# A change to a kernel

A Trainium2 kernel in raw Bass. Each change is traced through the code before it is run; then its result is given, and at the end why.

## The inputs

The reference program's inputs, by name, type and shape:

~~~text
L0_attn_hidden_states: float32 [4, 1024, 256]
L0_attn_Wqa: float32 [256, 192]
L0_attn_Wqb: float32 [192, 2048]
L0_attn_Wkva: float32 [256, 128]
L0_attn_Wkvb: float32 [64, 3072]
L0_attn_Wo: float32 [2048, 256]
L0_ffn_gate_w: float32 [16, 256]
L0_ffn_w_gate_up: float32 [16, 256, 352]
L0_ffn_w_down: float32 [16, 176, 256]
L0_ffn_shared_gate_up: float32 [256, 704]
L0_ffn_shared_down: float32 [352, 256]
~~~

## The kernel

This version passes the check below. Parts that the changes do not touch are left out, as marked.

~~~python
from collections import namedtuple
from contextlib import ExitStack
import numpy as np
import concourse.bass as bass
from concourse import mybir
ALU = mybir.AluOpType
ACT = mybir.ActivationFunctionType
AX_X = mybir.AxisListType.X
F32, F16, BF16 = mybir.dt.float32, mybir.dt.float16, mybir.dt.bfloat16
I32, U32 = mybir.dt.int32, mybir.dt.uint32
ds = bass.ds
P = 128
B, S, D = 4, 1024, 256
H, QL, NOPE, ROPE, VD = 16, 192, 64, 64, 128
C = 64
HD = NOPE + ROPE
TB = S // P
NT = B * TB
KD = D // P
NQ = H * HD
E, I_E, TOPK = 16, 176, 2
SI = 2 * I_E
# ... lines 23 to 32 left out
GROUP = [8, 4, 2, 2, 1, 1, 1, 1]
UNITS = [H // g for g in GROUP]
# ... lines 35 to 47 left out
def units(t):
    return UNITS[t % TB]
def unit_of(t, u):
    return UB * (t // TB) + UPRE[t % TB] + u
def shares_rope(n):
# ... lines 53 to 60 stand in the diff
          "half_hi": (5, 2), "other_hi": (1, 2), "out": (5, 2), "down": (7, 2)}
THIRD = {**MIDDLE, "lat": (0, 2), "pe0": (1, 1), "pe1": (1, 3), "q0": (2, 1), "q1": (2, 3)}
SECOND = {"lat": (0, 3), "pe0": (1, 1), "half_lo": (1, 1), "pe1": (1, 3), "gate": (2, 0), "up": (2, 1), "out": (2, 2), "q0": (2, 3), "q1": (3, 1),
          "rope_sum": (3, 0), "half": (3, 0), "half_hi": (3, 1), "rope_hi": (3, 2), "rope_lo": (3, 3), "down": (4, 0), "up_hi": (2, 1), "other_hi": (1, 0)}
FIRST_TILE = {"gate": (0, 0), "up": (0, 1), "pe0": (0, 2), "pe1": (0, 3), "lat": (1, 0), "q0": (1, 1), "q1": (1, 2), "out": (1, 3),
# ... lines 66 to 71 stand in the diff
    if not has(tile):
        return False
    return (k, sub) == (None, None) if not has(t) else places_in(t)[name] == (k, sub)
OPENING = [("lat", 0), ("pe0", 0), ("pe1", 0), ("lat", 1), ("pe0", 1), ("pe1", 1), ("q0", 0), ("q0", 1), ("q1", 0), ("q1", 1)]
OPENING_HI = [("lat", 0), ("lat", 1), ("q0", 0), ("q1", 0), ("q0", 1), ("q1", 1)]
# ... lines 77 to 79 left out
        jobs = [(name, tile) for name, tile in (("lat", t + 2), ("pe0", t + 2), ("pe1", t + 2), ("q0", t + 2), ("q1", t + 2),
                                                ("gate", t - 2), ("up", t - 2), ("out", t - 1), ("down", t - 2)) if has(tile)]
        order += sorted(jobs, key=lambda job: places_in(t)[job[0]]) if has(t) else jobs
    return {job: k for k, job in enumerate(order)}
JOB = side_jobs()
def first_use(name, n):
    return divmod(OPENING.index((name, n)), 4)
def hi_count(name, n):
    return OPENING_HI.index((name, n)) + 1 if n < 2 else 3 * n + 1 + ("lat", "q0", "q1").index(name)
# ... lines 89 to 92 left out
A_Q, A_PE, A_KV, A_O, A_SG, A_SD, A_R, A_GU, A_D = range(9)
# ... lines 94 to 103 left out
def build(nc, x, wqaT, wqb_peT, wqb_nopeT, wkva, wkT, wvT, wo, gateT, wgu, wd, wsg, wsd,
# ... lines 105 to 107 left out
    with ctx:
        def sb(name, shape, dt):
            return ctx.enter_context(nc.sbuf_tensor(name, shape, dt))
        def sem(name):
            return ctx.enter_context(nc.semaphore(name))
# ... lines 113 to 136 left out
        amax = sb("amax", [P, 9], F32)
        amax_all = sb("amax_all", [P, 9], F32)
        winv = sb("winv", [P, 9], F32)
# ... lines 140 to 147 stand in the diff
        x_sb = sb("x_sb", [P, XS, D], F32)
# ... lines 149 to 162 left out
        k0T = sb("k0T", [P, 2, P], F16)
# ... lines 164 to 170 stand in the diff
        o_sb = sb("o_sb", [P, 512], F32)
# ... lines 172 to 180 left out
        den = sb("den", [P, D], F32)
# ... lines 182 to 192 left out
        s_ps = ctx.enter_context(nc.psum_tensor("s_ps", [P, 4, 512], F32))
        t_ps = ctx.enter_context(nc.psum_tensor("t_ps", [P, 2, 512], F32))
        of_ps = ctx.enter_context(nc.psum_tensor("of_ps", [P, 2, 512], F32))
        o_ps, f_ps = of_ps[:, 0, :], of_ps[:, 1, :]
        tt = [t_ps[:, g, :].bitcast(F16) for g in range(2)]
# ... lines 198 to 206 stand in the diff
                   m_xT m_xTs m_gu m_gate m_q m_hid m_hi m_lo m_hT m_hTs m_down m_y
# ... lines 208 to 221 left out
        first_free = [sem(f"first_free{k}") for k in range(4)]
# ... lines 223 to 232 left out
        r_nopeT, at = cut(ga, at, H // 2, QL)
        r_wkT, at = cut(ga, at, H // 2, 2 * C)
        r_qb, at = cut(ga, at, 2, H * C)
        r_wvT, at = cut(ga, at, H, C)
        r_wsd, at = cut(ga, at, 3, D)
        r_kv, at = cut(ga, at, KD, 2 * C)
        r_wo, at = cut(gb, 0, H, D)
        r_out, at = cut(gb, at, H // 2, D)
        r_wsg, at = cut(gb, at, KD, 2 * SI)
        r_wr, at = cut(gb, at, KD, E)
        QLB = QL - P
        BLOCKS = [(c, m) for c in (2, 3, 0, 1) for m in range(KD)]
        SPLITS = [
# ... lines 246 to 264 left out
        GU_PIECES, D_PIECES = KD * E * 2 * I_E // PIECE, 2 * E * D // PIECE
# ... lines 266 to 298 left out
        w_d, os_at = carve(os_mem, os_at, (NT, E), F32)
# ... lines 300 to 317 left out
        w_k = xn[:, 2 * NT:4 * NT].rearrange("p (t k) -> p t k", k=TOPK)
# ... lines 319 to 323 left out
        def q_latent(n, a, g):
            return early_qs[n][:, g, a, :, 0:NOPE] if n < 2 else qs[:, a, 8 * g:8 * g + 8, 0:NOPE]
        def q_rope(n, a):
            return early_qs[n][:, :, a, :, NOPE:HD] if n < 2 else qs[:, a, :, NOPE:HD]
        def rope_heads(n):
            heads = pe_of(n)[:, 0:H, :]
# ... lines 330 to 339 stand in the diff
            return (first_xT_in[n], 16) if n < 3 else (s.xT_in, 16 * (n - 2))
        def released(name, n):
            if n < 2:
                use, k = first_use(name, n)
                return first_free[k], use + 1
            return s.side_free, JOB[name, n] + 1
        def own_wait(eng):
            eng.sem_inc(s.passed, 1)
        block = ctx.enter_context(nc.Block())
        @block.sync
        def _(sp):
            def load(dst, src, done):
# ... lines 352 to 358 stand in the diff
                             (dest_f[:, :], tok_ids), (cos_sb[:, :, :], cos_t), (sin_sb[:, :, :], sin_t)):
                load(dst, src, s.c_in)
            def store_dense(q):
                sp.wait_ge(s.dense_done, q + 1)
                sp.dma_start(dense[q * P:(q + 1) * P, :], den[:, :]).then_inc(stored[q % 2], 16)
# ... lines 364 to 370 left out
            def turn_x(m):
                sp.wait_ge(s.ln1_done, 2 * (m + 1))
                if has(m - 3):
                    sp.wait_ge(s.side_made, JOB["q1", m - 3] + 1)
# ... lines 375 to 420 left out
            def section(t):
                n, p, q, m = t + 2, t - 1, t - 2, t + 4
                i = t % TB if has(t) else None
                if has(q) and i == 0:
                    turn_hidden(q)
                if has(p) and i == 1:
                    turn_output(p, 1)
                    load_residual(p)
                elif has(p):
                    load_residual(p)
                    turn_output(p, 1)
                if has(m - 1) and i == 1:
                    turn_x(m - 1)
                if has(m + 1):
                    load_x(m + 1)
                if has(q) and i != 0:
                    turn_hidden(q)
                if i == 1:
                    turn_output(t, 0)
                if has(n) and i == 1:
                    turn_keys(n)
                    turn_queries(n)
                if i in (0, 2, 3):
                    turn_output(t, 0)
                if has(n) and i in (0, 2, 3):
                    turn_keys(n)
                    turn_queries(n)
                if has(p):
                    turn_x2(p)
                if has(m) and i != 0:
                    turn_x(m)
                if has(t) and i >= 4:
                    turn_output(t, 0)
                if has(q) and q < NT - 1 and (i is None or i >= 4):
                    store_dense(q)
                if i == TB - 1 and has(t + 1):
                    turn_keys(t + 1)
                    turn_first_keys(t + 1)
                if has(n) and i >= 4:
                    if n % TB > 0:
                        turn_keys(n)
                    turn_queries(n)
                if has(q) and i is not None and i < 4:
                    store_dense(q)
            turn_x(0)
# ... lines 466 to 471 stand in the diff
                    turn_half_queries(n, g)
# ... lines 473 to 475 left out
            for t in range(NT):
                section(t)
# ... lines 478 to 569 left out
        def norm(eng, n, p, between=None):
# ... lines 571 to 593 left out
            eng.sem_inc(s.normed, 1)
# ... lines 595 to 597 left out
        def _(pe_):
            def mm(o, a, b, start, stop):
                return pe_.matmul(o, a, b, start=start, stop=stop)
# ... lines 601 to 603 left out
            def busy_id(o, count):
                for _ in range(count):
                    mm(o, id16[:, :], id16[:, :].unsqueeze(1).broadcast_to([P, 4, P]), True, True)
            pe_.wait_ge(s.filled, 1)
            busy(s_ps[:, 1, :], pT[:, 0, 0, 0, :], 9)
            def fold_queries(n, k):
                c, m = BLOCKS[n]
                src, rows = (r_qb if c < 2 else r_pe), (QLB if k else P)
# ... lines 612 to 618 stand in the diff
            pe_.wait_ge(s.w_a1, 16 * 2)
            for n in range(4):
                fold_queries(n, 1).then_inc(s.wq_made, 1)
                if n == 1:
# ... lines 623 to 630 stand in the diff
                    pe_.wait_ge(s.scales, 1)
                mm(of_ps[:, bank, at_:at_ + 2 * C], r_nopeT[:, h, 0:P], r_wkT[:, h, :], True, True)
                last = mm(t_ps[0:QLB, bank, at_:at_ + 2 * C], r_nopeT[:, h, P:QL], r_wkT[:, h, :], True, True)
                if h % 4 == 3:
                    last.then_inc(s.qb_made, 1)
# ... lines 636 to 646 stand in the diff
                first = True
                for k in done:
                    for a, b in ((0, 0), (0, 1), (1, 0)):
                        last = mm(o, lhs(a, k), rhs(b, k), first, k == done[-1] and a == 1)
                        first = False
                return last
            def side_bank(name, tile):
                if JOB[name, tile] > 0:
                    pe_.wait_ge(s.side_free, JOB[name, tile])
            def project(n, name, c0, w):
                if n < 2:
                    use, k = first_use(name, n)
                    if use > 0:
                        pe_.wait_ge(first_free[k], use)
                    else:
                        pe_.wait_ge(s.qb_copied, k // 2 + 1)
                else:
                    side_bank(name, n)
                pe_.wait_ge(*x_turned(n))
# ... lines 666 to 671 stand in the diff
                pe_.wait_ge(s.x2T_in, 16 * (q + 1))
                if q == 0:
                    pe_.wait_ge(s.lo_made, len(SPLITS))
                split_product(f_ps[:, SI:SI + E], lambda a, k: x2T[:, a, k, :], lambda b, k: wr_sb[:, b, k, :], list(range(KD)))
                split_product(f_ps[:, 0:SI], lambda a, k: x2T[:, a, k, :], lambda b, k: wsg_sb[:, b, k, 0:SI],
                              list(range(KD))).then_inc(s.side_made, 1)
            def ups(q):
                side_bank("up", q)
                split_product(f_ps[:, 0:SI], lambda a, k: x2T[:, a, k, :], lambda b, k: wsg_sb[:, b, k, SI:2 * SI],
                              list(range(KD))).then_inc(s.side_made, 1)
            def out_projection(p):
                if p == 0:
                    pe_.wait_ge(s.lo_made, FIRST + 2)
# ... lines 685 to 687 left out
                split_product(f_ps[:, 0:D], lambda a, k: oT[:, k // n, n * a + k % n, :], lambda b, k: wout[:, b, k, :],
                              list(range(H // 2))).then_inc(s.side_made, 1)
# ... lines 690 to 719 left out
            def scores(t, u, h):
                i = t % TB
                G, par, L = GROUP[i], u % 2, (i + 1) * P
# ... lines 723 to 747 left out
            def turn(t, u, h):
                i, g_ = t % TB, unit_of(t, u)
                L = (i + 1) * P
# ... lines 751 to 757 left out
            def values(t, u):
                i, g_ = t % TB, unit_of(t, u)
                G, U = GROUP[i], units(t)
# ... lines 761 to 773 left out
                last.then_inc(s.pv_made, 1)
            def turn_table(k, job):
                pe_.wait_ge(s.side_free, JOB[job] + 1)
# ... lines 777 to 785 left out
            def section(t):
                if not has(t):
                    values_behind(t, 0)
                    side(t)
                    return
                for k in range(units(t)):
# ... lines 792 to 809 stand in the diff
                        turn_table(1, ("down", NT - 3))
                side(t, units(t), 0)
            def fold_block(n):
                pe_.wait_ge(s.lo_made, n - 2)
# ... lines 814 to 817 left out
            pe_.wait_ge(s.lo_made, 1)
            latent(0)
            pe_.wait_ge(s.lo_made, 3)
            project(0, "pe0", H * NOPE, 512)
            pe_.wait_ge(s.lo_made, 5)
            project(0, "pe1", H * NOPE + 512, 512)
            pe_.wait_ge(s.rows_ready, 2)
            row_sum(s_ps[:, 3, 0:1], 8)
            row_sum(s_ps[:, 3, 0:1], 9).then_inc(s.row_sums, 1)
# ... lines 827 to 832 left out
            pe_.wait_ge(s.lo_made, 7)
# ... lines 834 to 836 left out
            pe_.wait_ge(s.lo_made, FIRST)
# ... lines 838 to 840 left out
            busy_id(s_ps[:, 3, :], 4)
# ... lines 842 to 847 stand in the diff
            pe_.wait_ge(s.tab_ready, 1)
# ... lines 849 to 931 left out
        def _(act):
            def copy(o, i):
                return act.copy(o, i)
            def scaled(o, i, factor):
                return act.activation(o, i, ACT.Copy, scale=factor)
            def load(dst, src, done):
                act.dma_start(dst, src).then_inc(done, 16)
            load(r_wqaT[0:QLB, 1, :], wqaT[P:QL, :], s.w_a1)
            load(r_pe[0:QLB, 1, :], wqb_peT[P:QL, :], s.w_a1)
# ... lines 941 to 953 stand in the diff
                copy(r_qb[0:QLB, 1, hf * 512:(hf + 1) * 512], t_ps[0:QLB, hf, :]).then_inc(s.qb_copied, 1)
            def hi_parts(splits):
                for raw, hi, lo, rows, col in splits:
                    act.activation(hi[0:rows], raw[0:rows], ACT.Copy, scale=winv[0:rows, col:col + 1]).then_inc(s.hi_made, 1)
            def hi_block(n):
                act.wait_ge(s.wq_made, n + 1)
# ... lines 960 to 966 stand in the diff
                    act.wait_ge(s.rope_done, n)
# ... lines 968 to 972 left out
                bank = bank_of("lat", n)
                scaled(pe_of(n)[:, H, :], bank[:, C:2 * C], f_k)
                scaled(ks_sb[:, n % KS, 0, 0:C], bank[:, 0:C], f_k).then_inc(s.hi_q, 1)
            def rope_copy(n, g):
                act.wait_ge(s.side_made, JOB[f"pe{g}", n] + 1)
# ... lines 978 to 981 left out
            def query_hi(n, g):
                act.wait_ge(s.side_made, JOB[f"q{g}", n] + 1)
                if n > 1 and g == 0:
                    act.wait_ge(q_in[(n - 1) % 2], 16 * ((n - 1) // 2 + 1))
                scaled(q_latent(n, 0, g), bank_of(f"q{g}", n).rearrange("p (h r) -> p h r", r=NOPE),
                       f_qn).then_inc(s.hi_q, 1)
# ... lines 988 to 1026 left out
            def exps(t, u, h):
                i, par, g_ = t % TB, u % 2, unit_of(t, u)
# ... lines 1029 to 1038 stand in the diff
                                       accum_out=ssum[:, t % 2, u:u + 1]).then_inc(s.exp_done, 2)
                    return
                for g, j0, j1 in halves(i)[h]:
                    base = 1024 * par + s_off(i, g)
                    last = act.activation(probs[:, par, g * L:(g + 1) * L], s_flat[:, base:base + L],
                                          ACT.Exp, bias=nmax[:, par, g:g + 1],
                                          accum_out=ssum[:, t % 2, u * G + g:u * G + g + 1])
                last.then_inc(s.exp_done, 1)
# ... lines 1047 to 1051 left out
            def prob_hi(t, u, h):
                g_ = unit_of(t, u)
                if g_ >= 2 and h == 0:
                    act.wait_ge(s.pv_made, g_ - 1)
                w = P * len(half_tiles(t % TB, h))
                act.wait_ge(s.p_made, 2 * g_ + h + 1)
                copy(pT[:, u % 2, 0, h, 0:w], t_ps[:, h, 0:w]).then_inc(s.hi_p, 1)
            def expert_loads(t, k):
                if (t, k) == (2, 0):
                    act.wait_ge(s.lo_made, FIRST + 3)
                if (t, k) == (1, 0):
                    for half in (half_in[1], q_in[1]):
                        act.wait_ge(half, 16)
# ... lines 1065 to 1067 left out
                if t == 3:
                    e4 = slice(k // 2 * E4, (k // 2 + 1) * E4)
                    if k == 0:
                        act.wait_ge(s.lo_made, len(SPLITS))
                    load(d_raw[0:KE, k % 2, e4], wd_v[:, k % 2, e4], s.w_d)
            def section(t):
# ... lines 1074 to 1092 stand in the diff
                        hi_parts(SPLITS[SPLIT_AT[t, k]])
                    expert_loads(t, k)
                side(t, units(t), 0)
            act.wait_ge(s.scales, 1)
# ... lines 1097 to 1101 left out
            act.wait_ge(s.scales, 2)
# ... lines 1103 to 1106 left out
            act.wait_ge(s.scales, 3)
# ... lines 1108 to 1113 left out
            rope_hi(1)
# ... lines 1115 to 1122 stand in the diff
                act.wait_ge(s.m_xT, n + 1)
                copy(xgT[:, par, :, :, :].rearrange("p a k n -> p (a k n)"), tt[par][:, 0:4 * P]).then_inc(s.m_xTs, 1)
# ... lines 1125 to 1127 left out
            def expert_hi(n, par):
                act.wait_ge(s.m_hid, n + 1)
                copy(m_hs[:, par, 0, :], m_h[:, par, :]).then_inc(s.m_hi, 1)
# ... lines 1131 to 1155 left out
            for n in range(EARLY):
# ... lines 1157 to 1166 left out
                if n == 24:
                    act.wait_ge(s.c_w, 1)
                    act.activation(w_e[:, :, :].rearrange("p t e -> p (t e)"), w_d[:, :, :].rearrange("p t e -> p (t e)"),
                                   ACT.Exp).then_inc(s.w_exp, 1)
                    act.activation(w_t[:, :], w_t[:, :], ACT.Exp).then_inc(s.w_exp, 1)
# ... lines 1172 to 1182 left out
        def _(dve):
            def link(ins):
                link.n += 1
                ins.then_inc(s.prep, 1)
# ... lines 1187 to 1193 stand in the diff
                dve.tensor_copy(id16[:, :], id32[:, :])
                dve.tensor_copy(idbf[:, :], id32[:, :])
                dve.tensor_copy(maskbf[:, :], probs[:, 1, 0:P])
                dve.tensor_copy(tri16[:, :], probs[:, 0, 0:P])
# ... lines 1198 to 1205 left out
                dve.sem_inc(s.c_ready, 1)
                dve.sem_inc(s.m_y, 1)
            def largest(o, src):
                return dve.tensor_reduce(o, src, AX_X, ALU.max, apply_absolute_value=True)
            def scales(cols, bound=None):
                src = amax_all[:, cols] if bound is None else bound
                link(dve.tensor_scalar(amax_all[:, cols], src, 1e-30, None, ALU.max))
                link(dve.tensor_scalar(wamp[:, cols], amax_all[:, cols], 1.0 / (WMAX if bound is None else WBOUND), None, ALU.mult))
                link(dve.reciprocal(winv[:, cols], wamp[:, cols]))
            def lo_parts(first, last):
                for k in range(first, last):
                    raw, hi, lo, rows, col = SPLITS[k]
                    dve.wait_ge(s.hi_made, k + 1)
                    dve.scalar_tensor_tensor(lo[0:rows], raw[0:rows], winv[0:rows, col:col + 1], hi[0:rows],
                                             ALU.mult, ALU.subtract).then_inc(s.lo_made, 1)
            def row_bounds():
                for k, (rows, done) in enumerate(((P, s.w_a0), (QLB, s.w_a1))):
# ... lines 1223 to 1230 stand in the diff
                dve.sem_inc(s.rows_ready, 1)
            def first_scales():
                dve.wait_ge(s.row_sums, 1)
                scales(slice(A_PE, A_KV + 1), f_ps[:, 0:2])
                dve.sem_inc(s.scales, 1)
# ... lines 1236 to 1240 left out
                dve.sem_inc(s.scales, 1)
                lo_parts(3, 5)
            def query_bounds():
# ... lines 1244 to 1250 left out
                dve.sem_inc(s.rows_ready, 1)
            def query_scales():
                dve.wait_ge(s.row_sums, 2)
                scales(slice(A_Q, A_Q + 1), s_ps[:, 3, 0:1])
                link(dve.tensor_scalar(f_qn, f_qr, wamp[:, A_Q:A_Q + 1], winv[:, A_PE:A_PE + 1], ALU.mult, ALU.mult))
                dve.sem_inc(s.scales, 1)
            def other_magnitudes():
                link(dve.memset(r_wsd[SI - 2 * P:P, 2, :], 0.0))
                dve.wait_ge(s.w_b, 16 * 4)
# ... lines 1260 to 1275 stand in the diff
                link(dve.tensor_scalar(f_sd, f_sd, wamp[:, A_SD:A_SD + 1], None, ALU.mult))
                dve.sem_inc(s.scales, 1)
            def expert_magnitudes(first, last):
                half = GU_PIECES
                for k in range(KD):
                    dve.wait_ge(w_gu[k], 16 * E // E4)
                if last > half:
                    dve.wait_ge(s.w_d, 16 * 2 * E // E4)
# ... lines 1284 to 1286 left out
                if last == len(PIECES):
# ... lines 1288 to 1290 left out
                    dve.sem_inc(s.gu_amax, 1)
# ... lines 1292 to 1300 left out
                dve.scalar_tensor_tensor(ks_sb[:, n % KS, 1, 0:C], bank_of("lat", n)[:, 0:C], f_k, ks_sb[:, n % KS, 0, 0:C],
                                         ALU.mult, ALU.subtract).then_inc(released("lat", n)[0], 1)
# ... lines 1303 to 1306 left out
            def query_lo(n, g):
                dve.wait_ge(s.hi_q, hi_count(f"q{g}", n))
# ... lines 1309 to 1313 left out
            def rope_turned(n):
                dve.wait_ge(s.rot_s, 3 * n + 1)
                dve.tensor_tensor(pe_of(n), pe_of(n), rot2, ALU.add).then_inc(s.rot_s, 1)
# ... lines 1317 to 1319 left out
            def rope_lo(n):
                dve.wait_ge(s.rot_s, 3 * n + 3)
                dve.tensor_tensor(ks_sb[:, n % KS, 1, C:HD], pe_of(n)[:, H, :], ks_sb[:, n % KS, 0, C:HD], ALU.subtract)
                dve.tensor_tensor(q_rope(n, 1), rope_heads(n), q_rope(n, 0), ALU.subtract).then_inc(s.rope_done, 1)
            def out_norm(p, hh):
# ... lines 1325 to 1332 stand in the diff
                    dve.wait_ge(s.lo_o, half)
                dve.tensor_tensor(o_sb[:, :].rearrange("p (h c) -> p h c", c=C), o_ps.rearrange("p (h c) -> p h c", c=C),
                                  rsum[:, :].unsqueeze(2).broadcast_to([P, H // 2, C]), ALU.mult).then_inc(s.o_ready, 1)
            def out_lo(p, hh):
                dve.wait_ge(s.hi_o, 2 * p + hh + 1)
                dve.tensor_tensor(os_[:, 1, :], o_sb[:, :], os_[:, 0, :], ALU.subtract).then_inc(s.lo_o, 1)
            def residual(p):
                dve.wait_ge(s.side_made, JOB["out", p] + 1)
                dve.wait_ge(x1_in[p % 2], 16 * (p // 2 + 1))
                dve.scalar_tensor_tensor(x1[:, p % 2, :], f_ps[:, 0:D], f_out, x1[:, p % 2, :],
                                         ALU.mult, ALU.add).then_inc(s.side_free, 1)
            def first_means():
                dve.wait_ge(xin[0], 16 * 2)
                dve.wait_ge(xin[1], 16)
                for k in range(3):
                    last = dve.bn_stats(ln_st[:, k, 0:6], first_x[k])
                last.then_inc(s.stat_s, 3)
                dve.wait_ge(s.stat_s, 3)
                for k in range(3):
                    last = dve.bn_aggr(ln_mv[:, k, :], ln_st[:, k, 0:6])
                last.then_inc(s.stats, 3)
# ... lines 1354 to 1382 left out
            def up_hidden(q):
                dve.wait_ge(s.side_made, JOB["up", q] + 1)
                dve.scalar_tensor_tensor(hid[:, :], hid[:, :], HSCALE, f_ps[:, 0:SI], ALU.mult, ALU.mult).then_inc(s.side_free, 1)
            def places(q):
                dve.wait_ge(s.side_made, JOB["down", q] + 1)
                dve.tensor_tensor(f_ps[:, D + 2 * E:D + 3 * E], f_ps[:, D:D + E], used[:, :], ALU.add).then_inc(s.slot_s, 1)
                dve.tensor_tensor(used[:, :], used[:, :], f_ps[:, D + E:D + 2 * E], ALU.add).then_inc(s.slot_s, 1)
# ... lines 1390 to 1394 left out
                dve.scalar_tensor_tensor(den[:, :], f_ps[:, 0:D], f_sd, x1[:, q % 2, :], ALU.mult,
                                         ALU.add).then_inc(s.dense_done, 1)
# ... lines 1397 to 1399 left out
                for k in range(TOPK):
                    last = dve.tensor_tensor_reduce(place_k[:, k, :], f_ps[:, D + 2 * E:D + 3 * E], pick[:, k, :], 1.0, 0.0,
                                                    ALU.mult, ALU.add, slot_f[:, k:k + 1])
                last.then_inc(s.side_free, 1)
# ... lines 1404 to 1409 stand in the diff
                if due("q0", n, t, k, sub):
# ... lines 1411 to 1422 left out
                if t % TB == 0 and has(p) and (k, sub) == (0, 3):
                    dve.wait_ge(s.pv_made, unit_of(t, 0))
# ... lines 1425 to 1439 left out
            def maxima(t, u):
                i, par, g_ = t % TB, u % 2, unit_of(t, u)
                G, L = GROUP[i], (i + 1) * P
# ... lines 1443 to 1456 stand in the diff
                for h in range(2):
                    dve.wait_ge(s.s_made, 2 * g_ + h + 1)
                    bank = s_ps[:, 2 * par + h, :]
                    if G == 1:
                        _, j0, j1 = halves(i)[h][0]
                        last = dve.tensor_reduce(smax[:, par, h:h + 1], bank[:, 0:(j1 - j0) * P], AX_X, ALU.max, negate=True)
                    else:
                        n = G // 2
                        view = bank.rearrange("p (g n) -> p g n", g=n)[:, :, 0:(i + 1) * P]
                        last = dve.tensor_reduce(nmax[:, par, h * n:(h + 1) * n], view, AX_X, ALU.max, negate=True)
                if G > 1:
                    last.then_inc(s.max_ready, 1)
                    return
                last.then_inc(s.half_maxs, 1)
                dve.wait_ge(s.half_maxs, half_unit(t, u) + 1)
                dve.tensor_tensor(nmax[:, par, 0:1], smax[:, par, 0:1], smax[:, par, 1:2], ALU.min).then_inc(s.max_ready, 1)
# ... lines 1473 to 1482 left out
            def prob_lo(t, u, h):
                w = P * len(half_tiles(t % TB, h))
# ... lines 1485 to 1495 stand in the diff
            query_bounds()
# ... lines 1497 to 1514 left out
            for k in range(4):
                dve.wait_ge(first_free[k], 3 if k < 2 else 2)
# ... lines 1517 to 1522 stand in the diff
            assert len(SEARCH_AT) == len(PIECES)
# ... lines 1524 to 1562 left out
            def later_table():
# ... lines 1564 to 1567 left out
                dve.sem_inc(s.tab_made, 1)
            def store_table(k, first, last):
                dve.wait_ge(s.tab_turned, k)
                link(dve.tensor_copy(tab[:, :, first:last], f_ps[0:1, 0:2 * P].rearrange("p (a n) -> p a n", a=2)[:, :, 0:last - first]))
                dve.sem_inc(s.tab_ready, 1)
            def section(t):
                for k in range(units(t)):
                    side(t, k, 0)
                    prob_lo(t, k, 0)
# ... lines 1577 to 1591 stand in the diff
                        expert_scales()
                    if (t, k) == (NT - 1, 10):
                        early_blocks()
                    if (t, k) == (NT - 1, 11):
                        early_table()
                    if (t, k) == (NT - 1, 12):
                        early_slots()
                    if (t, k) == (NT - 1, 14):
# ... lines 1600 to 1608 stand in the diff
                dve.scalar_tensor_tensor(m_m[:, :], m_g[:, :], 1.0, s_ps[:, par, 0:I_E], ALU.add, ALU.mult).then_inc(s.m_q, 1)
# ... lines 1610 to 1686 left out
        def _(pool):
# ... lines 1688 to 1745 left out
            def expert_rows(p):
# ... lines 1747 to 1750 left out
                pool.tensor_scalar(dest_f[:, :], dest_f[:, :], 1.0, None, ALU.add).then_inc(s.row_s, 1)
                pool.wait_ge(s.row_s, 2 * p + 2)
            def scatter(q):
                par = q % 2
                pool.wait_ge(s.side_free, JOB["down", q] + 1)
# ... lines 1756 to 1763 left out
            def section(t):
                n, p, q = t + 2, t - 1, t - 2
                i = t % TB if has(t) else None
                if i == 0 and has(q):
                    picks(q)
                    hidden_lo(q)
                if has(p) and i != 1:
# ... lines 1771 to 1780 stand in the diff
                if i in (0, 2, 3):
                    out_lo(t, 0)
                if i == 1:
                    norm(pool, t + 4, p, lambda: out_lo(t, 0))
                elif t < NT:
                    norm(pool, t + 4, p)
                if has(p):
                    expert_rows(p)
                if i is not None and i >= 4:
                    out_lo(t, 0)
                if has(q):
                    scatter(q)
                if t == 13:
                    pool.wait_ge(s.gu_amax, 1)
                    pool.partition_all_reduce(amax_all[:, A_GU:A_D + 1], amax[:, A_GU:A_D + 1], P, bass.bass_isa.ReduceOp.max).then_inc(s.gu_red, 1)
                if i is not None:
                    for e in experts_in(t):
                        split_expert(e)
# ... lines 1799 to 1876 left out
~~~

## The check

Each version is built for the chip and then run in the instruction-level simulator with its race detector on. The run must end, and the outputs must be finite and agree with the reference within bounds. A version can fail by a data race, a semaphore race, a deadlock, NaN or inf, wrong values, a read of memory that it has not written, or a refusal by the build. The simulator fills memory that was never written with NaN and refuses most reads of bytes that still belong to an earlier tile.

## Change 1, to the kernel above

~~~diff
--- before.py
+++ after.py
@@ -53,8 +53,6 @@
     return n < 2 or n % TB in (2, 3)
 def half_unit(t, u):
     return H * (t // TB) + u
-def shifted(i, u):
-    return UNITS[i] == 2 and u == 0
 LONG = {"lat": (0, 2), "pe0": (1, 2), "pe1": (2, 2), "q0": (3, 2), "q1": (4, 2), "gate": (5, 2), "up": (6, 2), "up_hi": (6, 2),
         "out": (7, 2), "half": (8, 3), "half_hi": (9, 2), "other_hi": (1, 2), "down": (10, 2)}
 MIDDLE = {"lat": (0, 1), "pe0": (0, 2), "pe1": (0, 3), "q0": (1, 2), "q1": (2, 2), "gate": (3, 2), "up": (4, 2), "up_hi": (4, 3), "half": (4, 3),
@@ -66,6 +64,7 @@
               "rope_sum": (1, 2), "rope_hi": (1, 3), "half": (1, 3), "half_hi": (2, 0), "rope_lo": (2, 0), "down": (2, 0), "up_hi": (0, 1), "other_hi": (1, 0)}
 START = {**FIRST_TILE, "pe0": (0, 0), "pe1": (0, 1), "lat": (0, 2)}
 SIDE = [FIRST_TILE, SECOND, THIRD, MIDDLE, LONG, LONG, LONG, LONG]
+OTHER_SCALES = 3
 def places_in(t):
     return START if t == 0 else SIDE[t % TB]
 def due(name, tile, t, k, sub):
@@ -140,8 +139,9 @@
         wamp = sb("wamp", [P, 9], F32)
         fac = sb("fac", [P, 10], F32)
         f_att, f_root, f_qr, f_k, f_out, f_sgh, f_sd, f_guh, f_ed, f_qn = (fac[:, k:k + 1] for k in range(10))
-        row_kv = sb("row_kv", [P, 1], F32)
-        row_q = sb("row_q", [P, 10], F32)
+        ones32 = sb("ones32", [P, P], F32)
+        smax = sb("smax", [P, 2, 8], F32)
+        row_q, row_kv = (smax[:, :, :].rearrange("p a n -> p (a n)")[:, a:b] for a, b in ((0, 10), (10, 11)))
         row_a, row_b, row_n, row_ab = row_q[:, 0:2], row_q[:, 2:4], row_q[:, 4:8].rearrange("p (k h) -> p k h", k=2), row_q[:, 8:10]
         amax_e = sb("amax_e", [P, 40], F32)
         amax_o = sb("amax_o", [P, 8], F32)
@@ -164,7 +164,6 @@
         ckv = sb("ckv", [P, 2, TB, C], F16)
         probs = sb("probs", [P, 2, S], F32)
         pT = sb("pT", [P, 2, 2, 2, 512], F16)
-        smax = sb("smax", [P, 2, 8], F32)
         nmax = sb("nmax", [P, 2, 8], F32)
         ssum = sb("ssum", [P, 2, H], F32)
         rsum = sb("rsum", [P, H // 2], F32)
@@ -198,9 +197,9 @@
         ot = of_ps[:, 0, :].bitcast(F16)
         s_flat = s_ps[:, :, :].rearrange("p a n -> p (a n)")
         names = """c_in w_k w_a0 w_a1 w_o w_kv w_b filled c_ready qb_made qb_copied wq_made wo_made wo_copied prep
-                   rows_ready row_sums amax_ready amax_reduced scales hi_made lo_made w_d
+                   rows_ready row_sums amax_ready scales hi_made lo_made w_d
                    stat_s stats ln_s normed row_s ln1_done xT_in side_made side_free hi_q rope_s rot_s rope_done ckv_ready
-                   s_made maxs half_maxs max_ready exp_done p_made hi_p lo_p pv_made sum_done
+                   s_made half_maxs max_ready exp_done p_made hi_p lo_p pv_made
                    o_evs o_ready hi_o lo_o oT_in ln2_done x2T_in gate_done hi_h lo_h hT_in
                    lg_done top_s ix_ready pick_s mask_ready slot_s slot_done dense_done
                    used_ready pads tab_ready tab_made tab_turned gu_amax gu_red gu_scale split
@@ -330,10 +329,10 @@
             return heads.rearrange("p (g h) r -> p g h r", g=2) if n < 2 else heads
         def pe_of(n):
             return early_pe[n] if n < 2 else pe
-        ones32 = probs[:, 0, P:2 * P]
         first_x = [x_sb[:, 0, :], x_sb[:, 1, :], x1[:, 0, :]]
         first_xs = [xs[:, :], xs2[:, 1, 0, 0:2 * D], xs2[:, 0, 0, 0:2 * D]]
         early_banks = [o_ps, t_ps[:, 0, :], f_ps, t_ps[:, 1, :]]
+        OUT_BANKS = [0, 3, 2, 0]
         def bank_of(name, n):
             return early_banks[first_use(name, n)[1]] if n < 2 else f_ps
         def x_turned(n):
@@ -352,7 +351,7 @@
                 sp.dma_start(dst, src).then_inc(done, 16)
             load(r_wqaT[:, 0, :], wqaT[0:P, :], s.w_a0)
             load(r_pe[:, 0, :], wqb_peT[0:P, :], s.w_a0)
-            load(r_nopeT[0:NOPE], wqb_nopeT[0:NOPE], s.w_k)
+            load(r_nopeT, wqb_nopeT, s.w_k)
             load(r_wkT, wkT, s.w_k)
             for dst, src in ((id32[:, :], ident), (probs[:, 1, 0:P], causal), (probs[:, 0, 0:P], tri),
                              (iota_e_sb[:, :], iota_e), (iota_k_sb[:, :], iota_k), (iota_p_sb[:, :], iota_p),
@@ -466,6 +465,10 @@
             turn_x(1)
             load_x(3)
             turn_x(2)
+            load(r_wsg, wsg.rearrange("(k p) n -> p k n", p=P), s.w_b)
+            load(r_wsd[:, 0:2, :], wsd[0:2 * P, :].rearrange("(k p) n -> p k n", p=P), s.w_b)
+            load(r_wsd[0:SI - 2 * P, 2, :], wsd[2 * P:SI, :], s.w_b)
+            load(r_wr, gateT.rearrange("(k p) n -> p k n", p=P), s.w_b)
             for n in range(2):
                 turn_keys(n)
                 for g in range(2):
@@ -612,7 +615,7 @@
                 return mm(s_ps[:, n % 4, :], r_wqaT[0:rows, k, m * P:(m + 1) * P], src[0:rows, k, c % 2 * 512:c % 2 * 512 + 512],
                           k == 0, k == 1)
             def row_sum(o, col):
-                return mm(o, ones32, row_q[:, col:col + 1], col == 8, col == 9)
+                return mm(o, ones32[:, :], row_q[:, col:col + 1], col == 8, col == 9)
             pe_.wait_ge(s.w_a0, 16 * 2)
             for n in range(4):
                 fold_queries(n, 0)
@@ -623,8 +626,8 @@
                     pe_.wait_ge(s.rows_ready, 1)
                     row_sum(f_ps[:, 0:1], 8)
                     row_sum(f_ps[:, 0:1], 9)
-                    mm(f_ps[:, 1:2], ones32, row_kv[:, :], True, True).then_inc(s.row_sums, 1)
-            pe_.wait_ge(s.w_k, 16 * 3)
+                    mm(f_ps[:, 1:2], ones32[:, :], row_kv[:, :], True, True).then_inc(s.row_sums, 1)
+            pe_.wait_ge(s.w_k, 16 * 2)
             for h in range(H // 2):
                 bank, at_ = h // 4, (h % 4) * 2 * C
                 if h == 4:
@@ -636,11 +639,14 @@
             def fold_out(pair):
                 if pair == 0:
                     pe_.wait_ge(s.w_o, 16 * 2)
+                if pair < 3:
+                    k = OUT_BANKS[pair]
+                    pe_.wait_ge(first_free[k], 3 if k < 2 else 2)
                 else:
-                    pe_.wait_ge(s.wo_copied, pair)
+                    pe_.wait_ge(s.wo_copied, 1)
+                bank = early_banks[OUT_BANKS[pair]]
                 for h in range(4 * pair, 4 * pair + 4):
-                    made = mm(of_ps[h % 2 * C:(h % 2 + 1) * C, 0, h % 4 // 2 * D:][:, 0:D], r_wvT[:, h, :], r_wo[:, h, :],
-                              True, True)
+                    made = mm(bank[h % 2 * C:(h % 2 + 1) * C, h % 4 // 2 * D:][:, 0:D], r_wvT[:, h, :], r_wo[:, h, :], True, True)
                 made.then_inc(s.wo_made, 1)
             def split_product(o, lhs, rhs, done):
                 n = len(done)
@@ -666,6 +672,10 @@
                 split_product(bank_of(name, n)[:, 0:w], lambda a, k: xT[:, n % 3, a, k, :], lambda b, k: wq[:, b, k, c0:c0 + w],
                               list(range(KD))).then_inc(s.side_made, 1)
             def latent(n):
+                if n == OTHER_SCALES:
+                    side_bank("lat", n)
+                    pe_.wait_ge(s.amax_ready, 1)
+                    mm(f_ps[:, 2 * C:2 * C + 4], ones32[:, :], amax[:, A_O:A_R + 1], True, True)
                 project(n, "lat", NQ, 2 * C)
             def gates(q):
                 side_bank("gate", q)
@@ -792,18 +802,10 @@
                     side(t, k, 0)
                     turn(t, k, 0)
                     scores_ahead(t, k, 0)
-                    if (t, k) == (0, 0):
-                        fold_out(0)
                     side(t, k, 1)
                     turn(t, k, 1)
-                    if (t, k) == (0, 0):
-                        fold_out(1)
                     scores_ahead(t, k, 1)
-                    if (t, k) == (0, 0):
-                        fold_out(2)
                     side(t, k, 2)
-                    if (t, k) == (0, 0):
-                        fold_out(3)
                     values_behind(t, k)
                     side(t, k, 3)
                     if (t, k) == (NT - 1, 13):
@@ -842,6 +844,9 @@
             for u in range(2):
                 for h in range(2):
                     scores(0, u, h)
+                fold_out(2 * u)
+                fold_out(2 * u + 1)
+            pe_.wait_ge(s.wo_copied, 3)
             for t in range(NT):
                 section(t)
             values(NT - 1, units(NT - 1) - 1)
@@ -941,13 +946,10 @@
             for k in range(3):
                 load(first_x[k], x[k * P:(k + 1) * P, :], xin[k % XS])
             load(r_kv, wkva.rearrange("(k p) n -> p k n", p=P), s.w_kv)
-            load(r_nopeT[NOPE:P], wqb_nopeT[NOPE:P], s.w_k)
+            act.wait_ge(s.filled, 1)
+            copy(den[:, 0:1], pT[:, 0, 0, 0, 0:1])
             load(r_wvT, wvT, s.w_o)
             load(r_wo, wo.rearrange("(h d) n -> d h n", d=VD), s.w_o)
-            load(r_wsg, wsg.rearrange("(k p) n -> p k n", p=P), s.w_b)
-            load(r_wsd[:, 0:2, :], wsd[0:2 * P, :].rearrange("(k p) n -> p k n", p=P), s.w_b)
-            load(r_wsd[0:SI - 2 * P, 2, :], wsd[2 * P:SI, :], s.w_b)
-            load(r_wr, gateT.rearrange("(k p) n -> p k n", p=P), s.w_b)
             def query_factors(hf):
                 act.wait_ge(s.qb_made, hf + 1)
                 copy(r_qb[:, 0, hf * 512:(hf + 1) * 512], of_ps[:, hf, :])
@@ -960,7 +962,8 @@
                 hi_parts(SPLITS[1 + n:2 + n])
             def out_weights(pair):
                 act.wait_ge(s.wo_made, pair + 1)
-                copy(r_out[:, 2 * pair:2 * pair + 2, :].rearrange("p a n -> p (a n)"), o_ps).then_inc(s.wo_copied, 1)
+                copy(r_out[:, 2 * pair:2 * pair + 2, :].rearrange("p a n -> p (a n)"),
+                     early_banks[OUT_BANKS[pair]]).then_inc(s.wo_copied, 1)
             def latent_copies(n):
                 act.wait_ge(s.side_made, JOB["lat", n] + 1)
                 if n > 1:
@@ -1029,10 +1032,6 @@
                 G, L = GROUP[i], (i + 1) * P
                 if h == 0:
                     act.wait_ge(s.max_ready, g_ + 1)
-                if shifted(i, u):
-                    half = probs[:, par, h * (G // 2) * L:(h + 1) * (G // 2) * L]
-                    act.activation(half, half, ACT.Exp).then_inc(s.exp_done, 1)
-                    return
                 if G == 1:
                     if h == 0:
                         act.activation(probs[:, par, 0:L], s_flat[:, 1024 * par:1024 * par + L], ACT.Exp, bias=nmax[:, par, 0:1],
@@ -1074,19 +1073,12 @@
                 for k in range(units(t)):
                     side(t, k, 0)
                     prob_hi(t, k, 0)
-                    if (t, k) == (0, 0):
-                        out_weights(0)
                     side(t, k, 1)
                     exps_ahead(t, k, 0)
                     prob_hi(t, k, 1)
-                    if (t, k) == (0, 0):
-                        out_weights(1)
                     side(t, k, 2)
                     exps_ahead(t, k, 1)
                     side(t, k, 3)
-                    if (t, k) == (0, 0):
-                        out_weights(2)
-                        out_weights(3)
                     if (t, k) == (1, 0):
                         act.wait_ge(s.scales, 4)
                     if (t, k) in SPLIT_AT:
@@ -1115,8 +1107,12 @@
             query_hi(0, 1)
             query_hi(1, 0)
             query_hi(1, 1)
+            out_weights(0)
+            out_weights(1)
             exps(0, 0, 0)
             exps(0, 0, 1)
+            out_weights(2)
+            out_weights(3)
             for t in range(NT):
                 section(t)
             def xg_copy(n, par):
@@ -1187,7 +1183,7 @@
                 dve.wait_ge(s.prep, link.n)
             link.n = 0
             dve.memset(pT[:, 0, 0, 0, :], 1.0).then_inc(s.filled, 1)
-            dve.memset(ones32, 1.0)
+            dve.memset(ones32[:, :], 1.0)
             link(dve.memset(row_q[:, :], 0.0))
             def constants():
                 dve.wait_ge(s.c_in, 16 * 9)
@@ -1223,8 +1219,9 @@
                     dve.wait_ge(done, 16 * 2)
                     largest(row_a[0:rows, k:k + 1], r_wqaT[0:rows, k, :])
                     last = largest(row_b[0:rows, k:k + 1], r_pe[0:rows, k, :])
+                    if k == 0:
+                        first_means()
                 link(last)
-                first_means()
                 dve.wait_ge(s.w_kv, 16)
                 largest(row_kv[:, :], r_kv.rearrange("p k n -> p (k n)"))
                 link(dve.tensor_tensor(row_ab, row_a, row_b, ALU.mult))
@@ -1260,16 +1257,16 @@
                 for raw, col in ((r_wsg, A_SG), (r_wsd, A_SD), (r_wr, A_R)):
                     last = largest(amax[:, col:col + 1], raw.rearrange("p k n -> p (k n)"))
                 link(last)
+                dve.sem_inc(s.amax_ready, 1)
             def out_magnitudes():
                 for n in range(H // 4):
                     dve.wait_ge(s.wo_copied, n + 1)
                     last = largest(amax_o[:, n:n + 1], r_out[:, 2 * n:2 * n + 2, :].rearrange("p a n -> p (a n)"))
                 link(last)
-                link(largest(amax[:, A_O:A_O + 1], amax_o[:, 0:H // 4]))
-                dve.sem_inc(s.amax_ready, 1)
+                largest(amax[:, A_O:A_O + 1], amax_o[:, 0:H // 4])
             def other_scales():
-                dve.wait_ge(s.amax_reduced, 1)
-                scales(slice(A_O, A_R + 1))
+                dve.wait_ge(s.side_made, JOB["lat", OTHER_SCALES] + 1)
+                scales(slice(A_O, A_R + 1), f_ps[:, 2 * C:2 * C + 4])
                 dve.tensor_scalar(f_out, wamp[:, A_KV:A_KV + 1], wamp[:, A_O:A_O + 1], f_root, ALU.mult, ALU.mult)
                 dve.tensor_scalar(f_sgh, wamp[:, A_SG:A_SG + 1], 0.5, None, ALU.mult)
                 link(dve.tensor_scalar(f_sd, wamp[:, A_SG:A_SG + 1], wamp[:, A_SG:A_SG + 1], 0.5 / HSCALE, ALU.mult, ALU.mult))
@@ -1325,8 +1322,6 @@
                 U = units(p)
                 dve.wait_ge(s.pv_made, unit_of(p, (hh + 1) * (U // 2) - 1) + 1)
                 half = 2 * p + hh
-                if shifted(p % TB, hh):
-                    dve.wait_ge(s.sum_done, p // TB + 1)
                 dve.reciprocal(rsum[:, :], ssum[:, p % 2, hh * (H // 2):(hh + 1) * (H // 2)]).then_inc(s.o_evs, 1)
                 dve.wait_ge(s.o_evs, half + 1)
                 if half > 0:
@@ -1404,6 +1399,8 @@
             def side(t, k=None, sub=None):
                 n, p, q = t + 2, t - 1, t - 2
                 if due("lat", n, t, k, sub):
+                    if n == OTHER_SCALES:
+                        other_scales()
                     latent_lo(n)
                     if n % TB > 1:
                         latent_copy(n)
@@ -1443,14 +1440,7 @@
                 w = s_off(i, 1) if G > 1 else L
                 view = s_flat[:, 1024 * par:1024 * par + G * w].rearrange("p (g n) -> p g n", g=G)[:, :, 0:L]
                 dve.wait_ge(s.s_made, 2 * g_ + 2)
-                most = dve.tensor_reduce(nmax[:, par, 0:G], view, AX_X, ALU.max, negate=True)
-                if not shifted(i, u):
-                    most.then_inc(s.max_ready, 1)
-                    return
-                most.then_inc(s.maxs, 1)
-                dve.wait_ge(s.maxs, t // TB + 1)
-                dve.tensor_tensor(probs[:, par, 0:G * L].rearrange("p (g n) -> p g n", g=G), view,
-                                  nmax[:, par, 0:G].unsqueeze(2).broadcast_to([P, G, L]), ALU.add).then_inc(s.max_ready, 1)
+                dve.tensor_reduce(nmax[:, par, 0:G], view, AX_X, ALU.max, negate=True).then_inc(s.max_ready, 1)
             def half_maxima(t, u):
                 i, par, g_ = t % TB, u % 2, unit_of(t, u)
                 G = GROUP[i]
@@ -1485,11 +1475,6 @@
                 dve.wait_ge(s.hi_p, 2 * unit_of(t, u) + h + 1)
                 dve.tensor_tensor(pT[:, u % 2, 1, h, 0:w], t_ps[:, h, 0:w], pT[:, u % 2, 0, h, 0:w],
                                   ALU.subtract).then_inc(s.lo_p, 1)
-            def shifted_sums(t, u):
-                i = t % TB
-                G, L = GROUP[i], (i + 1) * P
-                dve.tensor_reduce(ssum[:, t % 2, 0:G], probs[:, u % 2, 0:G * L].rearrange("p (g n) -> p g n", g=G),
-                                  AX_X, ALU.add).then_inc(s.sum_done, 1)
             row_bounds()
             first_scales()
             constants()
@@ -1517,6 +1502,7 @@
             dve.sem_inc(s.side_free, len(OPENING))
             maxima(0, 0)
             maxima(0, 1)
+            out_magnitudes()
             SEARCH_AT = [(4, k) for k in (0, 4, 5, 8, 9, 11, 13, 15)] + [(5, k) for k in (0, 4, 5, 8, 9, 11, 13, 15)]
             SEARCH_AT += [(11, k) for k in (0, 3, 5, 6)] + [(12, k) for k in (0, 4, 5, 8, 9, 11, 12, 13, 15)]
             SEARCH_AT += [(13, k) for k in (0, 4, 5, 8, 9, 11, 12, 13, 15)]
@@ -1577,15 +1563,11 @@
                     side(t, k, 1)
                     maxima_ahead(t, k)
                     prob_lo(t, k, 1)
-                    if shifted(t % TB, k):
-                        shifted_sums(t, k)
                     side(t, k, 2)
                     side(t, k, 3)
                     search(t, k)
                     if (t, k) == (0, 0):
                         other_magnitudes()
-                    if (t, k) == (0, 1):
-                        out_magnitudes()
                     if (t, k) in SPLIT_AT:
                         lo_parts(SPLIT_AT[t, k].start, SPLIT_AT[t, k].stop)
                     if (t, k) == (14, 2):
@@ -1600,9 +1582,7 @@
                         store_table(1, 0, EARLY)
                 side(t, units(t), 0)
                 search(t, "end")
-            section(0)
-            other_scales()
-            for t in range(1, NT):
+            for t in range(NT):
                 section(t)
             def expert_product(n, par):
                 dve.wait_ge(s.m_gate, n + 1)
@@ -1771,10 +1751,6 @@
                     out_lo(p, 1)
                 if has(n):
                     rope(n)
-                if t == 0:
-                    pool.wait_ge(s.amax_ready, 1)
-                    pool.partition_all_reduce(amax_all[:, A_O:A_R + 1], amax[:, A_O:A_R + 1], P,
-                                              bass.bass_isa.ReduceOp.max).then_inc(s.amax_reduced, 1)
                 if i != 0 and has(q):
                     picks(q)
                     hidden_lo(q)
~~~

### Trace

1. The hunks, in order:
- `shifted` goes; `OTHER_SCALES = 3` arrives.
- `ones32` becomes its own [128,128] F32 buffer. `row_q` and `row_kv` become columns 0:10 and 10:11 of `smax`.
- Semaphores `amax_reduced`, `maxs`, `sum_done` go. `OUT_BANKS = [0, 3, 2, 0]` arrives.
- `r_nopeT` is loaded by one DMA, and the `w_k` wait becomes 32.
- The four `w_b` loads move from ACT to SP, after `turn_x(2)`.
- `fold_out` and `out_weights` move ahead of tile 0, over banks o_ps, t_ps[1], f_ps, o_ps.
- `latent(3)` gains a ones matmul into `f_ps[:, 128:132]`. `other_scales` reads it, and the Pool reduction goes.
- ACT gains a copy into `den[:, 0:1]`.
- `first_means` moves into the k == 0 trip of `row_bounds`.
- `out_magnitudes` moves to just after `maxima(0, 1)`.
- The shifted softmax path goes from `maxima`, `exps`, `out_norm` and the DVE section.

2. Overlay on `smax`. `row_q[:, :]` is zeroed over columns 0:10 by a linked memset, and column 10 is written by `largest(row_kv...)`. `smax` has 2*8 = 16 floats, so 11 fit. The other use is `half_maxima` with G == 1, in tiles with i == 7. The PE reads end before DVE passes `row_sums` 1 and 2, long before that. Columns 0:2 and 2:4 for rows beyond QLB keep the zero. No overlap in time.

3. `ones32`. `dve.memset(ones32[:, :], 1.0)` precedes the linked memset, and `rows_ready` is incremented after prep waits. PE waits `rows_ready` before `row_sum`. The later reader, `latent(3)`, needs the ones to survive; the old location in `probs` would have been overwritten, the new one is its own. Growth is about 0.5 KiB; the total cannot be formed.

4. `w_k`. Printed loads on it are now `r_nopeT` and `r_wkT`, giving 32, and PE waits 32. `query_bounds` is partly left out; a wait for 48 there would hang, but none is printed. For `w_b`, four loads give 64 and DVE waits `16 * 4`. SP reaches them after `turn_x(2)`, which waits `ln1_done` 6, and that does not depend on tile 0's attention. The memset of `r_wsd` covers partitions 96:128, and the load covers 0:96. ACT's splits of these follow `scales` 4, which follows the DVE wait.

5. `first_means` inside the loop. It waits xin[0] 32 and xin[1] 16, from ACT loads issued before ACT's new wait on `filled`. `filled` comes from the first DVE instruction. Does the inner `last` spoil the outer? It is a local of another function, and `link(last)` follows k == 1. No cycle.

6. The copy to `den`. The source `pT[:, 0, 0, 0, 0:1]` was written by the memset whose increment ACT awaits. ACT's own `prob_hi` overwrites pT later, behind ACT's wait for `p_made`. The next printed write of `den` is DVE's dense sum for q = 0, behind many ACT-to-DVE waits. Printed lines show no alias.

7. `fold_out`. By OPENING, bank 0 holds lat0, pe0_1, q1_0; bank 1 three others; bank 2 pe1_0, q0_0; bank 3 lat1, q0_1. So final counts are 3, 3, 2, 2, matching `3 if k < 2 else 2`. Pair 0 waits first_free[0] = 3, pair 1 first_free[3] = 2, pair 2 first_free[2] = 2. Pair 3 reuses o_ps after `wo_copied` 1, which is pair 0's copy. Each matmul is a group of its own, so clearing written-bits over a bank and its quadrants harms no sum.

8. Could this deadlock? PE makes scores(0,0), folds 0 and 1, scores(0,1), folds 2 and 3, then waits `wo_copied` 3. ACT copies 0 and 1, then `exps(0, 0, h)` waits `max_ready` 1. DVE gives that after `s_made` 2, already issued by PE. ACT then copies 2 and 3. DVE's `maxima(0, 1)` needs `s_made` 4, which PE gives after folds 0 and 1; those need only the `w_o` loads, issued early on ACT, and first_free counts reached before DVE's maxima. `out_magnitudes` waits `wo_copied` 4, which ACT reaches without DVE. It closes.

9. PE waits only 3 copies, while pair 3 still sits in o_ps. Is o_ps overwritten early? The first side job uses f_ps, copied by count 3, and `turn(0,0,1)` uses t_ps[1], copied by count 2. The writer of o_ps is `values(0, 0)`, on probabilities that ACT's `prob_hi` makes after `out_weights(3)` in ACT's FIFO; `hi_p` then leads to `lo_p`. The wait lines inside `values` are left out, but its operands come from those copies.

10. Removing the shift. It applied only where UNITS is 2, that is i = 0, u = 0. Now `maxima` increments `max_ready` once, and each `exps` half ends with `exp_done` + 1, the same counts. With G = 8, L = 128, the view spans 1024 columns, two banks. `ssum` is written by accum_out on ACT; DVE's `out_norm` waits `pv_made`, downstream of it. At t = 8, ACT's rewrite of `ssum[:, 0]` follows `max_ready`, which DVE issues after `out_norm(6, 1)`. The write to `probs[:, 0]` in tile 0 follows the same semaphore, after DVE's tri16 copy.

11. `amax`. Columns A_O..A_R are 3:7, four columns. A_O is written by an unlinked `largest` in `out_magnitudes`; does PE see it? `other_magnitudes` at (0,0) follows on DVE, links its own last reduction and waits, then increments `amax_ready`. A later instruction of the FIFO has finished, so the earlier one has. PE waits `amax_ready` 1.

12. The matmul in `latent(3)` passes `side_bank("lat", 3)` first. It writes columns 128:132; `project` then starts a group over 0:128. The Trainium skill's PSUM page says a starting matmul clears bits, not data, so the four sums stand. DVE waits `JOB["lat", 3] + 1`, reads them, and only later does `latent_lo(3)` release the bank through `side_free`. One PSUM tensor input is legal on VectorE.

13. A suspicion remains: ACT's `latent_copies(3)` waits the same `side_made` and reads `f_ps[:, 0:128]`, while DVE reads columns 128:132 of that bank. Formerly DVE's latent read came after `hi_q`; this new one does not. The PSUM page says ScalarE and VectorE reads of one bank and quadrant at the same time collide on the chip. No printed line separates the two reads. Bytes are disjoint and neither is a write, so an overlap race is absent; whether the check counts two reads as a bank conflict is not settled by the lines. `gates` likewise puts router logits and gate columns in one bank, but its reader lines are left out. This stays open.

14. Timing of the scales. They are now made at tile 1, (0,3). ACT waits `scales` 4 after its own side(1,0,3), and `latent_copies(3)` there does not need scales. `other_scales` waits only for PE. `residual(0)`, using `f_out`, is at (2,2). No cycle.

15. Values. The sum over partitions bounds each maximum, and `scales` with a bound uses WBOUND, as for A_KV. Factors use `wamp`, so they follow the new scale. WBOUND and HSCALE are left out, so `hid`'s range in fp16 cannot be computed.

16. Weighing: counts, banks and order close. The riskiest new access is the DVE read of `f_ps[:, 128:132]`; for the bytes, `dve.wait_ge(s.side_made, JOB["lat", OTHER_SCALES] + 1)` and the release by `latent_lo` close it. The read-beside-read in step 13 is the main remaining risk, then the range in step 15. A pass is forecast.

Verdict before the run: it passes the check (chance of passing: 66 in 100).

### Result

The version failed with a data race.

~~~text
PsumBankConflict: PSUM bank conflict (core 0): DVE READ(of_ps) and the earlier Activation READ(of_ps) both use PSUM bank 7, partitions 0-31, and nothing orders them: the earlier instruction is Activation instruction #83 and engine DVE is only synchronized with Activation instructions through #79.
Prior Instruction I-25739 : ACT Activation out=[dt.float16@ks_sb_set:[[768, 128], [1, 64]]] in=[dt.float32@of_ps_set+512:[[1024, 128], [1, 64]], 0, dt.float32@fac_set+3:[[10, 128], [1, 1]], 0] func=ActivationFunctionType.Copy  update:S[hi_q]++1
Current Instruction I-29955 : DVE TensorScalarPtr wait:S[side_made]>=16 out=[dt.float32@amax_all_set+3:[[9, 128], [1, 4]]] in=[dt.float32@of_ps_set+640:[[1024, 128], [1, 4]], 0.000000000000000000000000000001] op0=AluOpType.max reverse0=False op1=AluOpType.bypass reverse1=False apply_transpose=False is_tensor_scalar_addr=False is_scalar_tensor_tensor=False is_tensor_tensor_scan=False negate_second_output=False  update:S[prep]++1
~~~

## Trying a fix

Step 13 found it: Activation #83 is the `ks_sb` copy of `latent_copies(3)`, and I-29955 is `other_scales` reading `f_ps[:, 128:132]` in bank 7. DVE knows Activation only through #79. The repair needs `hi_q` at `hi_count("lat", 3)` = 10.

~~~diff
--- before.py
+++ after.py
@@ -1267,4 +1267,5 @@
             def other_scales():
                 dve.wait_ge(s.side_made, JOB["lat", OTHER_SCALES] + 1)
+                dve.wait_ge(s.hi_q, hi_count("lat", OTHER_SCALES))
                 scales(slice(A_O, A_R + 1), f_ps[:, 2 * C:2 * C + 4])
                 dve.tensor_scalar(f_out, wamp[:, A_KV:A_KV + 1], wamp[:, A_O:A_O + 1], f_root, ALU.mult, ALU.mult)
~~~

Both ACT reads of the latent bank precede the tenth `hi_q`, so DVE reads after them, and `latent_lo(3)` releases the bank only afterwards. ACT reaches that copy before it waits for `scales` 4, so no cycle arises. Nothing is allocated and no increment changes. What remains is a fault hidden behind this stop, such as a range error from the looser `WBOUND` scales or a conflict in left-out lines. Chance of passing: 82 in 100.

The patched version passed the check.

The run confirms that the wait on `hi_q` orders the pair and that the build and values hold; the patched version was not run on a chip. The patch cures the fault and keeps the whole change. It gives up only the overlap of the two reads, which was the fault. The `side_made` wait kept in front is now implied, since ACT waits for the same count before its copies. The printed lines show no second place to mend.

## Why change 1 failed

The deciding rule is on the Trainium skill's PSUM page: two engines on one bank and quadrant need ordering, reads against reads and disjoint columns included. Before the change `other_scales` took its maxima from the Pool reduction in SBUF, so it did not touch this bank. A chip would be harmed if the reads overlapped: the page measures `PSUM_COLLISION` and wrong data for ScalarE and VectorE reads.

The trace in hindsight. Step 13 found the exact pair and the missing order. It then left the verdict open, because the check perhaps did not count two reads of disjoint bytes as a bank conflict. The PSUM page it cited says that reads against reads collide, and no printed line ordered the pair. That was enough to forecast a failure. Step 16 then claimed that "counts, banks and order close", against step 13, and let the `side_made` wait close the read "for the bytes", though the unit is bank and quadrant.

Step 11's order for the unlinked `largest` into `amax` holds up: the patched version keeps those lines and the check accepted them. The numbers in steps 7 and 8 recount correctly. Step 2 says that columns 0:2 and 2:4 keep the zero beyond QLB, but only columns 1 and 3 do: the k == 0 trip writes columns 0 and 2 on all 128 partitions. Its conclusion stands. Step 8's claim that ACT reaches `wo_copied` 4 "without DVE" is loose: copies 2 and 3 stand behind `exps(0, 0, h)`, which waits for DVE's `max_ready` 1, but DVE gives that before `out_magnitudes`, so no cycle arises.

To carry over. When a change adds an access by one engine to a PSUM bank and quadrant that another engine also reads or writes, as with the VectorE and ScalarE reads here, look for semaphore waits that order the two accesses, directly or through a third engine. Disjoint columns and two reads do not excuse it, since the PSUM rule goes by bank and quadrant.
